# A change to a kernel

A Trainium2 kernel in raw Bass. Each change is traced through the code before it is run; then its result is given, and at the end why.

## The inputs

From the reference program:

~~~python
kernel_name = 'mk_adj_resnorm_d4_adj_r2_419e8f'
~~~

The reference program's inputs, by name, type and shape:

~~~text
x: float32 [64, 128, 256]
adj: float32 [64, 128, 128]
nodemask: bool [64, 128]
L0_gnn_W_qkv: float32 [256, 1536]
L0_gnn_W_out: float32 [512, 256]
L0_gnn_b_out: float32 [256]
L1_gnn_W1: float32 [512, 256]
L1_gnn_b1: float32 [512]
L1_gnn_gamma: float32 [512]
L1_gnn_beta: float32 [512]
L1_gnn_W2: float32 [256, 512]
L1_gnn_b2: float32 [256]
L2_gnn_Wv: float32 [256, 256]
L2_gnn_bv: float32 [256]
L2_gnn_aw: float32 [512, 1]
L2_gnn_ab: float32 [1]
L2_gnn_Wk: float32 [3, 256, 256]
L2_gnn_bk: float32 [3, 256]
L3_gnn_W: float32 [256, 512]
~~~

## The kernel

This version passes the check below. Parts that the changes do not touch are left out, as marked.

~~~python
from contextlib import ExitStack
import concourse.bass as bass
from concourse import mybir
F32 = mybir.dt.float32
F32R = mybir.dt.float32r
BF16 = mybir.dt.bfloat16
U8 = mybir.dt.uint8
ALU = mybir.AluOpType
ACT = mybir.ActivationFunctionType
AX_X = mybir.AxisListType.X
AX_XY = mybir.AxisListType.XY
P = 128
# ... lines 13 to 21 left out
def gnn_stack_kernel(nc, x, adj, nodemask, W_qkv, W_out, b_out, W1, b1, gamma, beta, W2, b2,
                     Wv, bv, aw, ab, Wk, bk, W3, out):
    NG, N, D = x.shape
    G = 2
    ITERS = NG // G
    DC = D // P
# ... lines 28 to 36 left out
    with ctx:
# ... lines 38 to 85 left out
        aT = pair("aT", [P, G, P])
# ... lines 87 to 92 left out
        xT0 = pair("xT0", [P, DC, G, P])
# ... lines 94 to 100 left out
        ys0 = at("ys0", [P, G, D])
        ysb = at("ysb", [P, G, D])
        x1 = at("x1", [P, G, D])
        x2 = at("x2", [P, G, D])
# ... lines 105 to 116 left out
        yv = at("yv", [P, G, D])
        yT = pair("yT", [P, G, D])
# ... lines 119 to 136 left out
        NORM0, NORMH, NORM1, NORM2, NORM3 = range(5)
        st = at("st", [P, 5, G, 6])
# ... lines 139 to 166 left out
        PS = ctx.enter_context(nc.psum_tensor("PS", [P, 8, 512], F32))
        bA, bB, bD, bC, bE, bP, bQ, bR = range(8)
        def sem(name):
            return ctx.enter_context(nc.semaphore(name))
        ld_wqkv, ld_wout, ld_w1, ld_w2, ld_w3, ld_wk, ld_vec, ld_mask, ld_gb = (
            sem(n) for n in ("ld_wqkv", "ld_wout", "ld_w1", "ld_w2", "ld_w3", "ld_wk", "ld_vec", "ld_mask", "ld_gb"))
        ident_ok = sem("ident_ok")
        pool_const = sem("pool_const")
        set_flat = sem("set_flat")
        set_maskf = sem("set_maskf")
        set_beta = sem("set_beta")
        set_prod = sem("set_prod")
        set_wji = sem("set_wji")
        set_pe = sem("set_pe")
        set_copy = sem("set_copy")
        set_hi = sem("set_hi")
        set_lo = sem("set_lo")
        set_small = sem("set_small")
        x_in, a_in, m_in, y_out = (sem(n) for n in ("x_in", "a_in", "m_in", "y_out"))
        (pe_adjT, pe_xT0, pe_qk, pe_D, pe_v, pe_vo, pe_DHT, pe_AT, pe_S, pe_PT, pe_PV, pe_OT, pe_y0) = (
            sem("pe_" + n) for n in ("adjT", "xT0", "qk", "D", "v", "vo", "DHT", "AT", "S", "PT", "PV", "OT", "y0"))
        (act_adjT, act_xT0, act_gate, act_qk, act_v, act_vo, act_DHT, act_AT, act_exp, act_PT, act_OT,
         act_gT, act_adjTb, act_mrow, act_mbc) = (
            sem("act_" + n) for n in ("adjT", "xT0", "gate", "qk", "v", "vo", "DHT", "AT", "exp", "PT", "OT",
                                        "gT", "adjTb", "mrow", "mbc"))
        (dve_xT0, dve_HT, dve_wone, dve_m33, dve_Be, dve_Dn, dve_DH, dve_vo, dve_sub, dve_O, dve_OT, dve_y0, dve_mv0,
         dve_deg, dve_x1) = (sem("dve_" + n) for n in ("xT0", "HT", "wone", "m33", "Be", "Dn", "DH", "vo", "sub", "O", "OT", "y0",
                                                "mv0", "deg", "x1"))
        (pool_resid0, pool_BHT, pool_gate, pool_gT, pool_rs0) = (
            sem("pool_" + n) for n in ("resid0", "BHT", "gate", "gT", "rs0"))
        (pe_ax, pe_h, pe_hT, pe_y1, pe_xT2, pe_Z01, pe_Z2, pe_si, pe_T1, pe_T2, pe_xT3, pe_Z3, pe_T3) = (
            sem("pe_" + n) for n in ("ax", "h", "hT", "y1", "xT2", "Z01", "Z2", "si", "T1", "T2", "xT3", "Z3", "T3"))
        (act_ax, act_relu, act_hT, act_xT2, act_Z01, act_Z2, act_E, act_Y, act_xT3, act_za, act_zb,
         act_u, act_aT, act_x1, act_al) = (
            sem("act_" + n) for n in ("ax", "relu", "hT", "xT2", "Z01", "Z2", "E", "Y", "xT3", "za", "zb", "u",
                                        "aT", "x1", "al"))
        (dve_ax, dve_hb, dve_mvh, dve_hT, dve_mv1, dve_xT2, dve_Z2, dve_sj, dve_al, dve_Y, dve_Yl, dve_o2,
         dve_mv2, dve_xT3, dve_zb, dve_o3, dve_mv3, dve_hn, dve_x2, dve_x3,
         dve_alw) = (
# ... lines 206 to 223 stand in the diff
            splits.append((raw[:, c, :, 0:2, :].rearrange("p h t d -> p t h d"), wqk[0][:, c], wqk[1][:, c], None,
                           (ld_wqkv, 16)))
        for c in range(DC):
            splits.append((raw[:, c, :, 2, :], wvo[0][:, c, 0:INNER].rearrange("p (h d) -> p h d", h=HEADS),
                           wvo[1][:, c, 0:INNER].rearrange("p (h d) -> p h d", h=HEADS), None, (ld_wqkv, 16)))
        SET_WVT, SET_W2T, SET_W1, SET_W3, SET_WVO, SET_BW, SET_MASK = 1, 2, 3, 4, 5, 6, 7
        FIRST_FROM_PSUM = len(splits)
        for c in range(DC):
            splits.append((PS[:, 2 + c, :], w1t[0][:, c], w1t[1][:, c], None, (set_pe, SET_W1)))
# ... lines 233 to 255 left out
        def set_up_done(eng):
            eng.wait_ge(set_hi, N_SPLITS)
            eng.wait_ge(set_lo, N_SPLITS)
            eng.wait_ge(set_copy, N_COPIES)
            eng.wait_ge(set_small, N_SMALL)
            eng.wait_ge(pool_const, 13)
        dve_past, pool_past = sem("dve_past"), sem("pool_past")
        def settle(eng):
            eng.sem_inc(dve_past if eng is nc.vector else pool_past, 1)
        block = ctx.enter_context(nc.Block())
        @block.sync
        def _(sp):
# ... lines 268 to 288 left out
            def store_group(j):
                sp.wait_ge(pool_out, j * G + G)
# ... lines 291 to 302 left out
        def _(pe):
# ... lines 304 to 346 left out
                                     start=(k == 0), stop=(k == HC - 1))
                last.then_inc(set_pe, 1)
                pe.wait_ge(set_maskf, 1)
                pe.transpose(PS[:, bA, 0:NG], maskf[:], ident[0:NG, 0:NG]).then_inc(set_pe, 1)
            def adjT_(i, j):
                pe.wait_ge(a_in, i * 16 + 16)
                if j is not None:
                    pe.wait_ge(dve_o2, j * G + 1)
# ... lines 355 to 367 stand in the diff
                bank = (bC, bD)[k % 2]
                if k == 0:
                    pe.wait_ge(act_xT0, i + 1)
                    pe.wait_ge(dve_xT0, i + 1)
                    pe.wait_ge(dve_O, i * G)
                if k == 1:
                    pe.wait_ge(dve_y0, i * G)
                if k >= 2:
                    pe.wait_ge(act_qk, i * 4 + k - 1)
                for m in range(2 * k, 2 * k + 2):
                    t, h = m // 4, 2 * (m % 4)
                    for c in range(DC):
                        last = mm3(PS[:, bank, (m % 2) * G * P:(m % 2 + 1) * G * P],
                                   both(wqk, A, c, t, slice(h, h + 2)), both(xT0, A, c),
                                   start=(c == 0), stop=(c == DC - 1))
                last.then_inc(pe_qk, 1)
            def D_(i):
                pe.wait_ge(act_adjT, i + 1)
# ... lines 386 to 391 left out
            def v_(i, g):
                bv_, bo_ = ((bB, bD), (bE, bC))[g]
                for c in range(DC):
                    last = mm3(PS[:, bv_, :], both(xT0, A, c, g), both(wvo, A, c, slice(0, INNER)),
# ... lines 396 to 398 left out
                for c in range(DC):
                    last = mm3(PS[:, bo_, 0:D], both(xT0, A, c, g), both(wvo, A, c, slice(INNER, INNER + D)),
# ... lines 401 to 413 left out
            def S_(i, t):
# ... lines 415 to 419 left out
                banks = ((bB, bD), (bC, bE))[t]
# ... lines 421 to 432 left out
            def PT_(i, t):
                pe.wait_ge(act_exp, i * G + t + 1)
                for h in range(HEADS):
                    last = pe.transpose(PS[:, (bB, bD)[h // 4], (h % 4) * P:(h % 4 + 1) * P], prob[:, t, h, :],
                                        ident[:])
                last.then_inc(pe_PT, 1)
            def PV_(i, t):
# ... lines 440 to 443 left out
                for slot in range(HEADS):
                    h = 2 * (slot % 4) + slot // 4
                    last = pe.matmul(PS[:, (bC, bE)[h // 4], (h % 4) * VX:(h % 4 + 1) * VX], probT[:, slot, :],
                                     vext[:, t, h, :], start=True, stop=True)
                last.then_inc(pe_PV, 1)
            def OT_(i, t, j):
                pe.wait_ge(dve_O, i * G + t + 1)
                if t == 0 and j is not None:
                    pe.wait_ge(act_E, j * 2 * G + 2 * G)
                for k in range(IC):
                    last = pe.transpose(PS[:, bP, k * P:(k + 1) * P], osb[:, 2 * k:2 * k + 2, :], ident[:])
                last.then_inc(pe_OT, 1)
            def W_(i, t):
                pe.wait_ge(act_OT, i * G + t + 1)
                pe.wait_ge(dve_OT, i * G + t + 1)
                if t == 0:
                    pe.wait_ge(pool_gT, i + 1)
                dst = PS[:, (bB, bD)[t], 0:D]
# ... lines 462 to 468 stand in the diff
                    last = pe.matmul(PS[:, (bP, bA)[g], c * P:(c + 1) * P], x1[:, g, c * P:(c + 1) * P], AT[:, g, :],
                                     start=True, stop=True)
                last.then_inc(pe_ax, 1)
            def h_(j, g):
                pe.wait_ge(act_ax, j * G + g + 1)
                pe.wait_ge(dve_ax, j * G + g + 1)
                for c in range(DC):
                    last = mm3(PS[:, (bR, bP)[g], :], both(axT, A, g, c), both(w1t, A, c),
                               start=(c == 0), stop=(c == DC - 1))
                last.then_inc(pe_h, 1)
            def hT_(j, g):
# ... lines 480 to 486 left out
            def y1_(j, g):
# ... lines 488 to 493 left out
            def xT_(j, src, ready, done):
                pe.wait_ge(ready, j * G + G)
                for c in range(DC):
                    for g in range(G):
                        last = pe.transpose(PS[:, bR, (c * G + g) * P:(c * G + g + 1) * P],
                                            src[:, g, c * P:(c + 1) * P], ident[:])
                last.then_inc(done, 1)
            def Z_(j, g, i):
# ... lines 502 to 504 left out
                elif i is not None:
# ... lines 506 to 515 left out
                pe.wait_ge(act_Z01, j * G + 1)
                for c in range(DC):
                    last = mm3(PS[:, bP, 0:G * P], both(wi, A, c), both(xT2, A, c), start=(c == 0), stop=(c == DC - 1))
                last.then_inc(pe_si, 1)
            def T1_(j, g):
                pe.wait_ge(dve_al, j + 1)
                pe.wait_ge(act_Z2, j * G + g + 1)
                pe.wait_ge(dve_Z2, j * G + g + 1)
                pe.wait_ge(act_Z01, j * G + g + 1)
# ... lines 525 to 531 stand in the diff
                pe.wait_ge(dve_xT3, j + 1)
                for c in range(DC):
                    last = mm3(PS[:, (bP, bA)[g], :], both(xT2, A, c, g), both(w3t, A, c),
                               start=(c == 0), stop=(c == DC - 1))
                last.then_inc(pe_Z3, 1)
            def T3_(j, g):
                pe.wait_ge(pool_aT, j + 1)
                pe.wait_ge(act_za, j * G + g + 1)
                pe.wait_ge(act_zb, j * G + g + 1)
                pe.wait_ge(dve_zb, j * G + g + 1)
                mm3(PS[:, (bQ, bE)[g], 0:D], both(aT, A, g), both(zb, A, g)).then_inc(pe_T3, 1)
            def group(i, j, n):
                F, B, L = i is not None, j is not None, n is not None
# ... lines 545 to 553 left out
                if B:
                    hT_(j, 0)
                    hT_(j, 1)
# ... lines 557 to 559 left out
                if B:
                    y1_(j, 0)
                    y1_(j, 1)
# ... lines 563 to 565 left out
                if B:
                    xT_(j, x2, dve_x2, pe_xT2)
                if F:
                    S_(i, 1)
                if B:
                    Z_(j, 0, i)
                if F:
                    PT_(i, 0)
                if B:
                    Z_(j, 1, i)
# ... lines 576 to 579 left out
                if B:
                    T1_(j, 0)
                    T1_(j, 1)
                if F:
                    OT_(i, 0, j)
                    PV_(i, 1)
                if B:
                    T2_(j, 0)
                    T2_(j, 1)
# ... lines 589 to 598 stand in the diff
                    qk_(n, 0)
                if B:
                    Z3_(j, 0)
# ... lines 602 to 614 stand in the diff
            group(0, None, 1)
            group(1, 0, 2)
            with pe.Fori(1, ITERS - 2) as j:
                group(j + 1, j, j + 2)
            group(ITERS - 1, ITERS - 2, None)
            group(None, ITERS - 1, None)
        @block.scalar
        def _(act):
            act.dma_start(mask8[:], nodemask).then_inc(ld_mask, 16)
# ... lines 624 to 633 left out
            copy = ACT.Copy
            def set_up():
                def move(dst, src, n):
                    act.wait_ge(set_pe, n)
                    act.activation(dst, src, copy).then_inc(set_copy, 1)
                for n, (src, hi, lo, factor, (ready, value)) in enumerate(splits):
# ... lines 640 to 643 left out
                    if factor is None:
                        act.activation(hi, src, copy).then_inc(set_hi, 1)
                    else:
                        act.wait_ge(ld_gb, 32)
                        act.activation(hi, src, copy, scale=factor).then_inc(set_hi, 1)
                move(bw_bc[:], PS[:, bR, 0:D], SET_BW)
                move(mask33[:], PS[:, bA, 0:NG], SET_MASK)
            def adjT_(i):
                act.wait_ge(pe_adjT, i + 1)
                act.wait_ge(act_adjTb, i)
# ... lines 654 to 660 stand in the diff
                act.activation(gate[:], adjT[:], ACT.Exp, scale=-1.0).then_inc(act_gate, 1)
            def mask_(i):
                act.wait_ge(m_in, i * 16 + 16)
                act.wait_ge(pe_S, i * G)
                act.wait_ge(pool_gate, i)
                for dst, a in ((mrow_l, 0), (mrow_r, 2)):
                    act.activation(dst[:].rearrange("p g n -> p (g n)"), mask_bc8[:], ACT.Identity,
                                   bias=mask_ab[:, a + 1:a + 2], scale=mask_ab[:, a:a + 1]).then_inc(act_mrow, 1)
                act.activation(mbc[:], mask_bc8[:], copy).then_inc(act_mbc, 1)
            def gT_(i):
                act.wait_ge(pool_gate, i + 1)
                act.activation(gT[0][:], gate[:], copy).then_inc(act_gT, 1)
            def carry(i):
                act.wait_ge(dve_al, i)
                act.wait_ge(pool_aT, i)
                act.activation(adjTb[:], adjT[:], copy).then_inc(act_adjTb, 1)
            def qk_(i, k):
                act.wait_ge(pe_qk, i * 4 + k + 1)
                act.activation(qk[:, 2 * k:2 * k + 2].rearrange("p m g n -> p (m g n)"),
                               PS[:, (bC, bD)[k % 2], :], copy).then_inc(act_qk, 1)
            def v_(i, g):
                bv_, bo_ = ((bB, bD), (bE, bC))[g]
                act.wait_ge(pe_v, i * G + g + 1)
                act.activation(vext[:, g, :, 0:DH], PS[:, bv_, :].rearrange("p (h d) -> p h d", h=HEADS), copy)\
# ... lines 685 to 687 left out
                act.activation(vo[0][:, g, :], PS[:, bo_, 0:D], copy, scale=m33[:, g:g + 1]).then_inc(act_vo, 1)
            def DHT_(i):
                act.wait_ge(pe_DHT, i + 1)
                act.activation(DHT[:].rearrange("p g n -> p (g n)"), PS[:, bA, 0:G * P], copy).then_inc(act_DHT, 1)
            def AT_(i):
                act.wait_ge(pe_AT, i + 1)
                act.activation(AT[:].rearrange("p g n -> p (g n)"), PS[:, bA, 0:G * P], copy).then_inc(act_AT, 1)
# ... lines 695 to 697 left out
            def PT_(i, t):
                act.wait_ge(pe_PT, i * G + t + 1)
                act.activation(probT[:].rearrange("p (b k) n -> p b (k n)", b=2), PS[:, bB:bD + 1, :], copy)\
                    .then_inc(act_PT, 1)
            def OT_(i, t):
                act.wait_ge(pe_OT, i * G + t + 1)
                act.activation(oT[0][:, t].rearrange("p k n -> p (k n)"), PS[:, bP, :], copy).then_inc(act_OT, 1)
            def u_(j, g):
                act.wait_ge(dve_Dn, j + 1)
                act.activation(resid[:, g], bw_bc[:], copy, scale=rA[:, g:g + 1]).then_inc(act_u, 1)
            def x1_(j, g):
                act.wait_ge(dve_x1, j * G + g + 1)
                act.activation(x1_twice[:, g], x1[:, g], copy, scale=2.0).then_inc(act_x1, 1)
            def aT_(j):
                act.wait_ge(pe_T3, j * G)
                act.wait_ge(act_adjTb, j + 1)
                act.activation(aT[0][:], adjTb[:], copy).then_inc(act_aT, 1)
            def ax_(j, g):
                act.wait_ge(pe_ax, j * G + g + 1)
                act.activation(axT[0][:, g].rearrange("p c n -> p (c n)"), PS[:, (bP, bA)[g], 0:D], copy)\
                    .then_inc(act_ax, 1)
# ... lines 719 to 721 left out
            def hT_(j, g):
                act.wait_ge(pe_hT, j * G + g + 1)
                act.activation(hT[0][:, g].rearrange("p k n -> p (k n)"), PS[:, (bQ, bR)[g], :], copy)\
                    .then_inc(act_hT, 1)
            def xT_(j, pe_done, done):
                act.wait_ge(pe_done, j + 1)
                act.activation(xT2[0][:].rearrange("p c g n -> p (c g n)"), PS[:, bR, :], copy).then_inc(done, 1)
            def Z01_(j, g):
                act.wait_ge(pe_Z01, j * G + g + 1)
                act.activation(z01[:, g].rearrange("p t d -> p (t d)"), PS[:, (bP, bR)[g], :], copy)\
                    .then_inc(act_Z01, 1)
            def Z2_(j, g):
                act.wait_ge(pe_Z2, j * G + g + 1)
                act.wait_ge(dve_sj, j * G + g + 1)
                act.activation(z2[0][:, g, 0:D], PS[:, (bQ, bA)[g], 0:D], copy).then_inc(act_Z2, 1)
            def E_(j, g):
                act.wait_ge(pe_si, j + 1)
                act.wait_ge(dve_sj, j * G + g + 1)
                src = PS[:, bP, g * P:(g + 1) * P]
                act.activation(e1[:, g], src, ACT.Exp, bias=sj[:, g, 0:1]).then_inc(act_E, 1)
                act.activation(e2[:, g], src, ACT.Exp, bias=sj[:, g, 1:2], scale=SLOPE).then_inc(act_E, 1)
            def al_(j):
                act.wait_ge(dve_alw, j + 1)
                act.activation(alT[0][:], al[:], copy).then_inc(act_al, 1)
            def Y_(j, g):
                act.wait_ge(dve_Y, j * G + g + 1)
                act.activation(yT[0][:, g], yv[:, g], copy).then_inc(act_Y, 1)
            def Z3_(j, g):
                act.wait_ge(pe_Z3, j * G + g + 1)
                act.activation(zb[0][:, g], PS[:, (bP, bA)[g], D:2 * D], copy).then_inc(act_zb, 1)
                act.activation(za[:, g], PS[:, (bP, bA)[g], 0:D], copy).then_inc(act_za, 1)
            def group(i, j, n):
                F, B, L = i is not None, j is not None, n is not None
# ... lines 755 to 768 left out
                if B:
                    aT_(j)
                    hT_(j, 0)
                if F:
                    DHT_(i)
                if B:
                    hT_(j, 1)
# ... lines 776 to 779 left out
                if B:
                    xT_(j, pe_xT2, act_xT2)
# ... lines 782 to 789 left out
                if B:
# ... lines 791 to 793 left out
                    Z01_(j, 1)
                    al_(j)
                if F:
                    PT_(i, 1)
                    OT_(i, 0)
                if B:
                    Y_(j, 0)
                    Y_(j, 1)
                if F:
# ... lines 803 to 810 stand in the diff
                    qk_(n, 0)
                if B:
                    Z3_(j, 0)
                    Z3_(j, 1)
                if F:
                    x1_(i, 0)
                    ax_(i, 0)
                if L:
                    qk_(n, 1)
                if F:
                    ax_(i, 1)
                    x1_(i, 1)
# ... lines 823 to 832 left out
        def _(dve):
            def f32(t):
                return t.bitcast(F32)
            def set_up():
# ... lines 837 to 844 left out
                def gate_vectors():
# ... lines 846 to 850 left out
                    dve.tensor_reduce(wji[:], prod[:], AX_X, ALU.add).then_inc(set_wji, 1)
# ... lines 852 to 854 left out
                    dve.tensor_reduce(bsum[:], bprod[:], AX_XY, ALU.add).then_inc(set_small, 1)
                    dve.wait_ge(set_small, 1)
                    dve.tensor_tensor(gate_c[:], bsum[:], ab_bc[:], ALU.add).then_inc(set_small, 1)
                    dve.tensor_reduce(bk_bc[:], bk_raw[:].rearrange("p k d -> p d k"), AX_X, ALU.add).then_inc(set_small, 1)
                for n, (src, hi, lo, factor, (ready, value)) in enumerate(splits):
# ... lines 860 to 862 left out
                        gate_vectors()
                    dve.wait_ge(set_hi, n + 1)
                    dve.wait_ge(ready, value)
                    if factor is None:
                        dve.tensor_tensor(lo, src, f32(hi), ALU.subtract).then_inc(set_lo, 1)
                    else:
                        dve.scalar_tensor_tensor(lo, src, factor, f32(hi), ALU.mult, ALU.subtract).then_inc(set_lo, 1)
            def low_part(lo, src, hi, hi_ready, value, done):
# ... lines 871 to 877 stand in the diff
                dve.wait_ge(scale_ready, value)
                dve.tensor_scalar(dst, src, mv[:, n, g, 0:1], rs[:, n, g, 1:2], ALU.subtract, ALU.mult)\
                    .then_inc(done, 1)
# ... lines 881 to 887 stand in the diff
                    dve.tensor_scalar(HT[:], adjT[:], 0.0, None, ALU.not_equal).then_inc(dve_HT, 1)
                    dve.tensor_copy(wone[:, :, 0:1], adjT[:, :, 0:1]).then_inc(dve_wone, 1)
                    dve.tensor_copy(m33[:], mask33[:, bass.ds(i * G, G)]).then_inc(dve_m33, 1)
                def counts():
                    dve.wait_ge(dve_HT, i + 1)
                    step.done(dve.tensor_reduce(cnt[:], HT[:], AX_X, ALU.add))
                    step.done(dve.tensor_scalar(cnt[:], cnt[:], 1.0, None, ALU.max))
                    dve.reciprocal(Be[:], cnt[:]).then_inc(dve_Be, 1)
                    dve.wait_ge(a_in, i * 16 + 16)
                    dve.tensor_reduce(degf[:], adj_in[:], AX_X, ALU.add).then_inc(dve_deg, 1)
                def Dn_():
                    dve.wait_ge(pe_D, i + 1)
                    step.done(dve.tensor_copy(dcol[:].rearrange("p g t -> p (g t)"), PS[:, bA, 0:2 * G]))
                    dve.tensor_scalar(dpos[:], dcol[:, :, 0], 0.0, None, ALU.is_gt).then_inc(dve_fstep, 1)
                    step.n += 1
                    step.done(dve.tensor_scalar(dsafe[:], dcol[:, :, 0], TINY, None, ALU.max))
                    step.done(dve.reciprocal(drec[:], dsafe[:]))
                    step.done(dve.tensor_tensor(Dn[:], drec[:], dpos[:], ALU.mult))
# ... lines 906 to 910 left out
                def vo_(g):
                    dve.wait_ge(act_vo, i * G + g + 1)
                    dve.scalar_tensor_tensor(vo[1][:, g], PS[:, (bD, bC)[g], 0:D], m33[:, g:g + 1], f32(vo[0][:, g]),
                                             ALU.mult, ALU.subtract).then_inc(dve_vo, 1)
                def scores(t):
                    dve.wait_ge(pe_S, i * G + t + 1)
                    return (PS[:, bB:bD + 1, :], PS[:, bC:bE + 1, :])[t].rearrange("p b (h n) -> p b h n", n=P)
                def max_(t):
                    s = scores(t)
                    step.done(dve.tensor_reduce(m8[:, t].rearrange("p (b h) -> p b h", b=2), s, AX_X, ALU.max))
                def sub_(t):
                    s = scores(t)
                    m = m8[:, t].rearrange("p (b h) -> p b h", b=2).unsqueeze(3).to_broadcast([P, 2, HEADS // 2, P])
                    dve.tensor_tensor(prob[:, t].rearrange("p (b h) n -> p b h n", b=2), s, m, ALU.subtract)\
                        .then_inc(dve_sub, 1)
                def O_(t):
                    dve.wait_ge(pe_PV, i * G + t + 1)
                    o = PS[:, bC:bE + 1, 0:HEADS // 2 * VX].rearrange("p b (h d) -> p b h d", d=VX)
                    step.done(dve.reciprocal(rl[:, t], o[:, :, :, DH]))
                    dve.tensor_tensor(osb[:].rearrange("p (b h) d -> p b h d", b=2), o[:, :, :, 0:DH],
                                      rl[:, t].unsqueeze(3).to_broadcast([P, 2, HEADS // 2, DH]), ALU.mult)\
                        .then_inc(dve_O, 1)
# ... lines 933 to 947 stand in the diff
                    low_part(axT[1][:, g].rearrange("p c n -> p (c n)"), PS[:, (bP, bA)[g], 0:D],
                             axT[0][:, g].rearrange("p c n -> p (c n)"), act_ax, j * G + g + 1, dve_ax)
                def hb_(g):
                    dve.wait_ge(pe_h, j * G + g + 1)
                    dve.tensor_tensor(hid[:, g], PS[:, (bR, bP)[g], :], b1_bc[:], ALU.add).then_inc(dve_hb, 1)
                def hstats_(g):
                    dve.wait_ge(act_relu, j * G + g + 1)
                    stats(step, hid[:, g], NORMH, g, dve_mvh)
                def hn_(g):
                    normalise(hid[:, g], hid[:, g], NORMH, g, pool_rsh, j * G + g + 1, dve_hn)
                def hT_(g):
                    low_part(hT[1][:, g].rearrange("p k n -> p (k n)"), PS[:, (bQ, bR)[g], :],
                             hT[0][:, g].rearrange("p k n -> p (k n)"), act_hT, j * G + g + 1, dve_hT)
                def y1_(g):
                    dve.wait_ge(pe_y1, j * G + g + 1)
                    dve.wait_ge(pool_resid1, j * G + g + 1)
                    dve.wait_ge(pool_out, j * G)
                    step.done(dve.tensor_tensor(ysb[:, g], PS[:, (bP, bQ)[g], 0:D], resid[:, g], ALU.add))
                    stats(step, ysb[:, g], NORM1, g, dve_mv1)
                def x2_(g):
                    normalise(x2[:, g], ysb[:, g], NORM1, g, pool_rs1, j * G + g + 1, dve_x2)
                def xT_(hi_ready, done):
                    low_part(xT2[1][:].rearrange("p c g n -> p (c g n)"), PS[:, bR, :],
                             xT2[0][:].rearrange("p c g n -> p (c g n)"), hi_ready, j + 1, done)
                def Z_(g):
                    s = PS[:, (bQ, bA)[g], D:D + 1]
                    dve.wait_ge(pe_Z2, j * G + g + 1)
                    step.done(dve.tensor_tensor(sj[:, g, 0:1], s, gate_c[:], ALU.add))
                    dve.tensor_scalar(sj[:, g, 1:2], sj[:, g, 0:1], SLOPE, None, ALU.mult).then_inc(dve_sj, 1)
                def z2_(g):
                    low_part(z2[1][:, g, 0:D], PS[:, (bQ, bA)[g], 0:D], z2[0][:, g, 0:D], act_Z2, j * G + g + 1,
                             dve_Z2)
                def al_():
                    dve.wait_ge(act_E, j * 2 * G + 2 * G)
                    step.done(dve.tensor_tensor(al[:], e1[:], e2[:], ALU.max))
                    dve.wait_ge(act_adjTb, j + 1)
                    dve.tensor_tensor(al[:], al[:], adjTb[:], ALU.mult).then_inc(dve_alw, 1)
                def all_():
                    dve.wait_ge(act_al, j + 1)
                    dve.wait_ge(dve_alw, j + 1)
                    dve.tensor_tensor(alT[1][:], al[:], f32(alT[0][:]), ALU.subtract).then_inc(dve_al, 1)
                def den_():
                    dve.wait_ge(pe_T1, j * G + G)
                    step.done(dve.tensor_scalar(den[:], PS[:, bQ:bR + 1, D], DEN_EPS, None, ALU.add))
                    step.done(dve.reciprocal(rden[:], den[:]))
                def Y_(g):
                    dve.wait_ge(act_Z01, j * G + g + 1)
                    b = (bQ, bR)[g]
# ... lines 996 to 1011 stand in the diff
                    step.done(dve.tensor_scalar(degb[:], degf[:], DEG_EPS, None, ALU.max))
                    step.done(dve.reciprocal(degb[:], degb[:]))
                def zb_(g):
                    dve.wait_ge(act_za, j * G + g + 1)
                    low_part(zb[1][:, g], PS[:, (bP, bA)[g], D:2 * D], zb[0][:, g], act_zb, j * G + g + 1, dve_zb)
                def o3_(g):
                    dve.wait_ge(pe_T3, j * G + g + 1)
                    dve.scalar_tensor_tensor(ysb[:, g], PS[:, (bQ, bE)[g], 0:D], degb[:, g:g + 1], za[:, g],
                                             ALU.mult, ALU.add).then_inc(dve_o3, 1)
# ... lines 1021 to 1034 stand in the diff
                if F:
                    incidence()
                if B:
                    hb_(1)
                    hstats_(0)
                    hstats_(1)
                    hn_(0)
                    hn_(1)
                if F:
                    Dn_()
                    vo_(0)
                if B:
                    hT_(0)
                    deg_()
                if F:
                    counts()
                if B:
                    hT_(1)
                if F:
                    vo_(1)
                if B:
                    y1_(0)
                    y1_(1)
                    x2_(0)
                    x2_(1)
                if F:
                    max_(0)
                if B:
                    xT_(act_xT2, dve_xT2)
                if F:
                    sub_(0)
                    max_(1)
                    sub_(1)
                if B:
                    Z_(0)
                    z2_(0)
                    Z_(1)
                    al_()
                    z2_(1)
                    all_()
                if F:
                    O_(0)
                if B:
                    den_()
                    Y_(0)
                    Y_(1)
# ... lines 1081 to 1108 stand in the diff
                    zb_(1)
                    o3_(0)
                if F:
                    back(i)[1](0)
                    back(i)[1](1)
                if B:
                    o3_(1)
                if F:
                    assert fstep.n == DVE_FSTEPS, fstep.n
                if B:
                    assert bstep.n == DVE_BSTEPS, bstep.n
# ... lines 1120 to 1129 left out
        def _(pool):
            def set_up():
# ... lines 1132 to 1151 left out
                for base in (0, DH):
                    for col, first in enumerate((BIG, -BIG, 0.0, 1.0)):
                        last = pool.memset(mask_ab[base:base + 1, col:col + 1], first)
                    last.then_inc(pool_const, 1)
            def scale(step, n, g, ready, value):
                pool.wait_ge(ready, value)
                step.done(pool.tensor_tensor(rs[:, n, g, 0:1], mv[:, n, g, 1:2], eps_c[:], ALU.add))
                return pool.tensor_tensor(rs[:, n, g, 1:2], rs[:, n, g, 0:1], mhalf[:], ALU.pow)
            def front(i):
                step = Steps(pool, pool_fstep, i, POOL_FSTEPS)
                def operator():
                    pool.wait_ge(dve_Be, i + 1)
                    settle(pool)
                    for g in range(G):
                        pool.tensor_scalar(BHT[:, g], HT[:, g], Be[:, g:g + 1], None, ALU.mult)\
                            .then_inc(pool_BHT, 1)
                def resid_():
                    pool.wait_ge(x_in, i * 16 + 16)
                    pool.tensor_tensor(ys0[:], xin[:], bout_bc[:].unsqueeze(1).to_broadcast([P, G, D]), ALU.add)\
                        .then_inc(pool_resid0, 1)
                def gate_():
                    pool.wait_ge(act_gate, i + 1)
                    pool.wait_ge(act_mbc, i + 1)
                    flat = gate[:].rearrange("p g n -> p (g n)")
                    step.done(pool.tensor_tensor(gate[:], gate[:], adjT[:], ALU.add))
                    pool.tensor_tensor(flat, flat, mbc[:], ALU.mult).then_inc(pool_gate, 1)
                def gT_():
                    pool.wait_ge(act_gT, i + 1)
                    pool.tensor_tensor(gT[1][:], gate[:], gT[0][:].bitcast(F32), ALU.subtract).then_inc(pool_gT, 1)
                def rs0_(t):
                    scale(step, NORM0, t, dve_mv0, i * G + t + 1).then_inc(pool_rs0, 1)
                return step, operator, resid_, gate_, gT_, rs0_
            def back(j):
                step = Steps(pool, pool_bstep, j, POOL_BSTEPS)
                def resid_(g):
                    pool.wait_ge(act_u, j * G + g + 1)
                    step.done(pool.tensor_tensor(resid[:, g], resid[:, g], b2_bc[:], ALU.add))
                    pool.wait_ge(act_x1, j * G + g + 1)
                    pool.tensor_tensor(resid[:, g], resid[:, g], x1_twice[:, g], ALU.add).then_inc(pool_resid1, 1)
                def rsh_(g):
                    scale(step, NORMH, g, dve_mvh, j * G + g + 1).then_inc(pool_rsh, 1)
                def rs1_(g):
                    scale(step, NORM1, g, dve_mv1, j * G + g + 1).then_inc(pool_rs1, 1)
                def rs2_(g):
                    scale(step, NORM2, g, dve_mv2, j * G + g + 1).then_inc(pool_rs2, 1)
                def out_(g):
                    step.done(scale(step, NORM3, g, dve_mv3, j * G + g + 1))
                    if g == 0:
                        pool.wait_ge(y_out, j * 16)
                    settle(pool)
                    pool.tensor_scalar(xout[:, g], ysb[:, g], mv[:, NORM3, g, 0:1], rs[:, NORM3, g, 1:2],
                                       ALU.subtract, ALU.mult).then_inc(pool_out, 1)
                def aT_():
                    pool.wait_ge(act_aT, j + 1)
                    pool.tensor_tensor(aT[1][:], adjTb[:], aT[0][:].bitcast(F32), ALU.subtract).then_inc(pool_aT, 1)
# ... lines 1207 to 1219 stand in the diff
                    resid_(0)
                    resid_(1)
                if F:
                    operator()
                    gate_()
                if B:
                    rs1_(0)
                    rs1_(1)
                if F:
                    gT_()
                    fresid_()
                if B:
# ... lines 1232 to 1237 stand in the diff
                    rs0_(0)
                    rs0_(1)
                if B:
                    out_(0)
                    out_(1)
                if F:
                    assert fstep.n == POOL_FSTEPS, fstep.n
                if B:
                    assert bstep.n == POOL_BSTEPS, bstep.n
# ... lines 1247 to 1276 left out
~~~

## The check

Each version is built for the chip and then run in the instruction-level simulator with its race detector on. The run must end, and the outputs must be finite and agree with the reference within bounds. A version can fail by a data race, a semaphore race, a deadlock, NaN or inf, wrong values, a read of memory that it has not written, or a refusal by the build. The simulator fills memory that was never written with NaN and refuses most reads of bytes that still belong to an earlier tile.

## Change 1, to the kernel above

~~~diff
--- before.py
+++ after.py
@@ -206,18 +206,22 @@
             sem("dve_" + n) for n in ("ax", "hb", "mvh", "hT", "mv1", "xT2", "Z2", "sj", "al", "Y", "Yl", "o2",
                                       "mv2", "xT3", "zb", "o3", "mv3", "hn", "x2", "x3",
                                       "alw"))
-        (pool_resid1, pool_rsh, pool_rs1, pool_rs2, pool_aT, pool_z0, pool_out) = (
-            sem("pool_" + n) for n in ("resid1", "rsh", "rs1", "rs2", "aT", "z0", "out"))
+        (pool_resid1, pool_rsh, pool_rs1, pool_rs2, pool_aT, pool_z0, pool_Yl, pool_out) = (
+            sem("pool_" + n) for n in ("resid1", "rsh", "rs1", "rs2", "aT", "z0", "Yl", "out"))
         dve_fstep, dve_bstep, pool_fstep, pool_bstep = (
             sem(n) for n in ("dve_fstep", "dve_bstep", "pool_fstep", "pool_bstep"))
         DVE_FSTEPS, DVE_BSTEPS, POOL_FSTEPS, POOL_BSTEPS = 7 + 3 * G, 5 + 8 * G, 1 + G, 6 * G
         class Steps:
             def __init__(self, eng, counter, i, per_group):
                 self.eng, self.counter, self.i, self.per_group, self.n = eng, counter, i, per_group, 0
-            def done(self, ins):
+            def count(self, ins):
                 self.n += 1
                 ins.then_inc(self.counter, 1)
-                self.eng.wait_ge(self.counter, self.i * self.per_group + self.n)
+                return self.n
+            def wait(self, n):
+                self.eng.wait_ge(self.counter, self.i * self.per_group + n)
+            def done(self, ins):
+                self.wait(self.count(ins))
         raw = wqkv_raw
         splits = []
         for c in range(DC):
@@ -355,13 +359,12 @@
                 for g in range(G):
                     last = pe.transpose(PS[:, bA, g * P:(g + 1) * P], adj_in[:, g, :], ident[:])
                 last.then_inc(pe_adjT, 1)
-            def xT0_(i, first):
+            def xT0_(i):
                 pe.wait_ge(x_in, i * 16 + 16)
-                if not first:
-                    pe.wait_ge(dve_y0, (i - 1) * G + 1)
+                pe.wait_ge(dve_O, i * G)
                 for c in range(DC):
                     for g in range(G):
-                        last = pe.transpose(PS[:, bB, (c * G + g) * P:(c * G + g + 1) * P],
+                        last = pe.transpose(PS[:, bE, (c * G + g) * P:(c * G + g + 1) * P],
                                             xin[:, g, c * P:(c + 1) * P], ident[:])
                 last.then_inc(pe_xT0, 1)
             def qk_(i, k):
@@ -462,7 +465,9 @@
                 for k in range(IC):
                     mm3(dst, both(oT, A, t, k), both(wout, A, k), start=(k == 0), stop=False)
                 mm3(dst, both(gT, A, t), both(vo, A, t), start=False, stop=True).then_inc(pe_y0, 1)
-            def ax_(j, g):
+            def ax_(j, g, n):
+                if g == 1 and n is not None:
+                    pe.wait_ge(act_adjT, n + 1)
                 pe.wait_ge(dve_x1, j * G + g + 1)
                 pe.wait_ge(act_AT, j + 1)
                 for c in range(DC):
@@ -525,7 +530,7 @@
                 mm3(PS[:, (bQ, bR)[g], 0:D + 2], both(alT, A, g), both(z2, A, g)).then_inc(pe_T1, 1)
             def T2_(j, g):
                 pe.wait_ge(act_Y, j * G + g + 1)
-                pe.wait_ge(dve_Yl, j * G + g + 1)
+                pe.wait_ge((dve_Yl, pool_Yl)[g], j + 1)
                 mm3(PS[:, (bA, bQ)[g], 0:D], both(alT, A, g), both(yT, A, g)).then_inc(pe_T2, 1)
             def Z3_(j, g):
                 pe.wait_ge(act_xT3, j + 1)
@@ -589,10 +594,12 @@
                 if F:
                     OT_(i, 1, j)
                     W_(i, 0)
+                if L:
+                    xT0_(n)
+                if F:
                     W_(i, 1)
                 if L:
                     adjT_(n, j)
-                    xT0_(n, not F)
                 if B:
                     xT_(j, x3, dve_x3, pe_xT3)
                 if L:
@@ -602,13 +609,13 @@
                     Z3_(j, 1)
                     T3_(j, 0)
                 if F:
-                    ax_(i, 0)
+                    ax_(i, 0, n)
                 if L:
                     qk_(n, 1)
                 if B:
                     T3_(j, 1)
                 if F:
-                    ax_(i, 1)
+                    ax_(i, 1, n)
             set_up()
             set_up_done(pe)
             group(None, None, 0)
@@ -654,7 +661,7 @@
                 act.activation(adjT[:].rearrange("p g n -> p (g n)"), PS[:, bA, 0:G * P], copy).then_inc(act_adjT, 1)
             def xT0_(i):
                 act.wait_ge(pe_xT0, i + 1)
-                act.activation(xT0[0][:].rearrange("p c g n -> p (c g n)"), PS[:, bB, :], copy).then_inc(act_xT0, 1)
+                act.activation(xT0[0][:].rearrange("p c g n -> p (c g n)"), PS[:, bE, :], copy).then_inc(act_xT0, 1)
             def gate_(i):
                 act.wait_ge(act_adjT, i + 1)
                 act.wait_ge(pool_gT, i)
@@ -803,8 +810,8 @@
                     carry(i)
                     OT_(i, 1)
                 if L:
+                    xT0_(n)
                     adjT_(n)
-                    xT0_(n)
                 if B:
                     xT_(j, pe_xT3, act_xT3)
                 if L:
@@ -871,7 +878,9 @@
                 dve.wait_ge(hi_ready, value)
                 dve.tensor_tensor(lo, src, f32(hi), ALU.subtract).then_inc(done, 1)
             def stats(step, src, n, g, done):
-                step.done(dve.bn_stats(st[:, n, g], src))
+                aggregate(step, step.count(dve.bn_stats(st[:, n, g], src)), n, g, done)
+            def aggregate(step, counted, n, g, done):
+                step.wait(counted)
                 settle(dve)
                 dve.bn_aggr(mv[:, n, g], st[:, n, g]).then_inc(done, 1)
             def normalise(dst, src, n, g, scale_ready, value, done):
@@ -881,7 +890,7 @@
             def front(i):
                 step = Steps(dve, dve_fstep, i, DVE_FSTEPS)
                 def xT0_():
-                    low_part(xT0[1][:].rearrange("p c g n -> p (c g n)"), PS[:, bB, :],
+                    low_part(xT0[1][:].rearrange("p c g n -> p (c g n)"), PS[:, bE, :],
                              xT0[0][:].rearrange("p c g n -> p (c g n)"), act_xT0, i + 1, dve_xT0)
                 def incidence():
                     dve.wait_ge(act_adjT, i + 1)
@@ -933,15 +942,19 @@
                 def OT_(t):
                     low_part(oT[1][:, t].rearrange("p k n -> p (k n)"), PS[:, bP, :],
                              oT[0][:, t].rearrange("p k n -> p (k n)"), act_OT, i * G + t + 1, dve_OT)
+                counted = {}
                 def y0_(t):
                     dve.wait_ge(pe_y0, i * G + t + 1)
                     dve.wait_ge(pool_resid0, i + 1)
                     dve.tensor_tensor(ys0[:, t], PS[:, (bB, bD)[t], 0:D], ys0[:, t], ALU.add).then_inc(dve_y0, 1)
+                def bn0_(t):
                     dve.wait_ge(dve_y0, i * G + t + 1)
-                    stats(step, ys0[:, t], NORM0, t, dve_mv0)
+                    counted[t] = step.count(dve.bn_stats(st[:, NORM0, t], ys0[:, t]))
+                def mv0_(t):
+                    aggregate(step, counted[t], NORM0, t, dve_mv0)
                 def x1_(t):
                     normalise(x1[:, t], ys0[:, t], NORM0, t, pool_rs0, i * G + t + 1, dve_x1)
-                return step, xT0_, incidence, counts, Dn_, vo_, max_, sub_, O_, OT_, y0_, x1_
+                return step, xT0_, incidence, counts, Dn_, vo_, max_, sub_, O_, OT_, y0_, bn0_, mv0_, x1_
             def back(j):
                 step = Steps(dve, dve_bstep, j, DVE_BSTEPS)
                 def ax_(g):
@@ -996,16 +1009,23 @@
                     dve.scalar_tensor_tensor(yv[:, g], PS[:, b, 0:D], rden[:, g:g + 1], z01[:, g, 1], ALU.mult,
                                              ALU.add)\
                         .then_inc(dve_Y, 1)
-                def Yl_(g):
-                    low_part(yT[1][:, g], yv[:, g], yT[0][:, g], act_Y, j * G + g + 1, dve_Yl)
+                def Yl_():
+                    low_part(yT[1][:, 0], yv[:, 0], yT[0][:, 0], act_Y, j * G + 1, dve_Yl)
+                counted = {}
                 def o2_(g):
                     dve.wait_ge(pe_T2, j * G + g + 1)
                     dve.wait_ge(pool_z0, j * G + g + 1)
                     dve.scalar_tensor_tensor(ysb[:, g], PS[:, (bA, bQ)[g], 0:D], rden[:, g:g + 1], z01[:, g, 0],
                                              ALU.mult, ALU.add).then_inc(dve_o2, 1)
+                def y2_(g):
                     dve.wait_ge(dve_o2, j * G + g + 1)
-                    step.done(dve.scalar_tensor_tensor(ysb[:, g], ysb[:, g], 0.0, x2[:, g], ALU.max, ALU.add))
-                    stats(step, ysb[:, g], NORM2, g, dve_mv2)
+                    counted[g] = step.count(
+                        dve.scalar_tensor_tensor(ysb[:, g], ysb[:, g], 0.0, x2[:, g], ALU.max, ALU.add))
+                def bn2_(g):
+                    step.wait(counted[g])
+                    counted[g] = step.count(dve.bn_stats(st[:, NORM2, g], ysb[:, g]))
+                def mv2_(g):
+                    aggregate(step, counted[g], NORM2, g, dve_mv2)
                 def x3_(g):
                     normalise(x3[:, g], ysb[:, g], NORM2, g, pool_rs2, j * G + g + 1, dve_x3)
                 def deg_():
@@ -1021,14 +1041,14 @@
                     dve.wait_ge(dve_o3, j * G + g + 1)
                     step.done(dve.scalar_tensor_tensor(ysb[:, g], ysb[:, g], 0.0, x3[:, g], ALU.max, ALU.add))
                     stats(step, ysb[:, g], NORM3, g, dve_mv3)
-                return (step, ax_, hb_, hstats_, hn_, hT_, y1_, x2_, xT_, Z_, z2_, al_, all_, den_, Y_, Yl_, o2_, x3_, deg_, zb_,
+                return (step, ax_, hb_, hstats_, hn_, hT_, y1_, x2_, xT_, Z_, z2_, al_, all_, den_, Y_, Yl_, o2_, y2_, bn2_, mv2_, x3_, deg_, zb_,
                         o3_)
             def group(i, j, n):
                 F, B, L = i is not None, j is not None, n is not None
                 if F:
-                    fstep, _, incidence, counts, Dn_, vo_, max_, sub_, O_, fOT_, y0_, x1_ = front(i)
-                if B:
-                    (bstep, ax_, hb_, hstats_, hn_, hT_, y1_, x2_, xT_, Z_, z2_, al_, all_, den_, Y_, Yl_, o2_, x3_, deg_, zb_,
+                    fstep, _, incidence, counts, Dn_, vo_, max_, sub_, O_, fOT_, y0_, bn0_, mv0_, x1_ = front(i)
+                if B:
+                    (bstep, ax_, hb_, hstats_, hn_, hT_, y1_, x2_, xT_, Z_, z2_, al_, all_, den_, Y_, Yl_, o2_, y2_, bn2_, mv2_, x3_, deg_, zb_,
                      o3_) = back(j)
                 if B:
                     hb_(0)
@@ -1081,28 +1101,39 @@
                 if F:
                     fOT_(0)
                 if B:
-                    Yl_(0)
-                    Yl_(1)
+                    Yl_()
                 if F:
                     O_(1)
                 if B:
                     o2_(0)
+                    o2_(1)
+                    y2_(0)
                 if F:
                     fOT_(1)
                 if B:
-                    o2_(1)
+                    y2_(1)
+                    bn2_(0)
+                    bn2_(1)
+                    mv2_(0)
+                    mv2_(1)
+                if F:
+                    y0_(0)
+                    bn0_(0)
+                if B:
                     x3_(0)
-                if F:
-                    y0_(0)
-                if B:
-                    x3_(1)
                 if L:
                     front(n)[1]()
                 if B:
+                    x3_(1)
+                if F:
+                    mv0_(0)
+                if B:
                     xT_(act_xT3, dve_xT3)
                 if F:
                     y0_(1)
                     x1_(0)
+                    bn0_(1)
+                    mv0_(1)
                     x1_(1)
                 if B:
                     zb_(0)
@@ -1207,13 +1238,17 @@
                 def z0_(g):
                     pool.wait_ge(act_Z01, j * G + g + 1)
                     pool.tensor_tensor(z01[:, g, 0], z01[:, g, 0], bk_bc[:], ALU.add).then_inc(pool_z0, 1)
-                return step, resid_, rsh_, rs1_, rs2_, out_, aT_, z0_
+                def Yl_():
+                    pool.wait_ge(act_Y, j * G + 2)
+                    pool.tensor_tensor(yT[1][:, 1], yv[:, 1], yT[0][:, 1].bitcast(F32), ALU.subtract)\
+                        .then_inc(pool_Yl, 1)
+                return step, resid_, rsh_, rs1_, rs2_, out_, aT_, z0_, Yl_
             def group(i, j, n):
                 F, B = i is not None, j is not None
                 if F:
                     fstep, operator, fresid_, gate_, gT_, rs0_ = front(i)
                 if B:
-                    bstep, resid_, rsh_, rs1_, rs2_, out_, aT_, z0_ = back(j)
+                    bstep, resid_, rsh_, rs1_, rs2_, out_, aT_, z0_, Yl_ = back(j)
                 if B:
                     rsh_(0)
                     rsh_(1)
@@ -1232,6 +1267,7 @@
                     aT_()
                     z0_(0)
                     z0_(1)
+                    Yl_()
                     rs2_(0)
                     rs2_(1)
                 if F:
~~~

### Trace

1. The diff, in order.
- New semaphore `pool_Yl`; `Steps` split into `count`, `wait`, `done`.
- PE `xT0_`: bank bB becomes bE, and its wait becomes `dve_O, i * G`. ACT and DVE `xT0_` read bE.
- PE `ax_` gains `n` and a wait on `act_adjT` for g=1.
- PE `T2_` waits for `dve_Yl` (g=0) or `pool_Yl` (g=1) at j+1.
- PE order: `xT0_(n)` moves before `W_(i, 1)`. ACT order: `xT0_(n)` comes before `adjT_(n)`.
- DVE: `stats` split into `bn_stats` and `aggregate`; `y0_` into `y0_/bn0_/mv0_`; `o2_` into `o2_/y2_/bn2_/mv2_`; `Yl_` handles g=0 only; issue order changed.
- Pool: new `Yl_` for g=1 after `z0_(1)`.

2. `Steps`. `done` is wait(count(ins)), as before. Front count: two in `counts`, five in `Dn_`, then G each from `max_`, `O_` and `bn0_`, giving 7+3G = 13, which matches `DVE_FSTEPS`. Back: per g, hstats 1, y1 2, Z 1, y2 1, bn2 1, o3 2, making 8G; al 1, den 2, deg 2 make 5. Both asserts hold.

3. Could a wait be met by a wrong increment, now that two counted instructions are open? Say `y2_(0)` counts c and `y2_(1)` c+1. `bn2_(0)` waits c, `bn2_(1)` waits c+1, `mv2_(0)` waits c+2, `mv2_(1)` waits c+3. All increments of `dve_bstep` come from VectorE, whose queue the Trainium skill's PSUM page describes as strict FIFO, so value c means the first c are done. `mv0_(t)` has only one count open. Each reader therefore waits for its own producer, and `settle(dve)` still stands before `bn_aggr`.

4. Bank bE before `xT0_(n)`. Its users in group i are v, `S_(i, 1)` and PV, the last read by `O_(t)`. With n = i+1, the wait is `dve_O >= (i+1)*G`, the value after `O_(1)`. For n=0 it is 0; `set_up_done(pe)` has already waited for all hi, lo and copy reads of set-up banks. For n=1 it is 2; in the loop j=1, n=3 it is 6; for the last n=ITERS-1 it is (ITERS-1)*2. T3 of an earlier group wrote bE before this group's PE writes there, so it is no closer than before.

5. Bank bE after `xT0_(n)`: `T3_(j, 1)` writes it in the same group. Does it wait for both readers? `qk_(n, 0)` is ahead of it on PE with `act_xT0, i + 1` and `dve_xT0, i + 1` (its i is n). Closed; without L there is no xT0.

6. Bank bB lost the wait `dve_y0, (i - 1) * G + 1`. The next writer is `v_(n, 0)`. `qk_(n, 1)` ahead of it waits `dve_y0, i * G` with i=n, which means both `y0_` reads of group n-1 are finished. bB and bD are both covered. `qk_(n, 0)` on bC has its own `dve_O` wait.

7. Bank bA, after the ACT swap. Formerly `act_xT0` implied that `adjT_(n)` had read bA; now it does not. The writers after `adjT_(n, j)` are `Z3_(j, 1)` and `ax_(i, 1)`. Z3 waits `act_xT3, j + 1`; on ACT, `adjT_(n)` stands before `xT_(j, pe_xT3, act_xT3)`, and ACT is FIFO. In group(0, None, 1) there is no Z3; there `ax_(0, 1, 1)` waits `act_adjT >= 2`, exactly adjT of n=1. In group(None, None, 0) neither follows, and `D_` waits for `act_adjT` later. Both writers are guarded.

8. `xT0` buffers. ACT overwrites `xT0[0]` after `pe_xT0`; the previous readers on PE, the last of them v of group i, are earlier there, where matmuls complete in program order. DVE writes `xT0[1]` after `act_xT0`. Nothing in W reads xT0.

9. Pool `Yl_`. It reads `yv[:, 1]` and `yT[0][:, 1]` after `act_Y >= j*G+2`; ACT `Y_(j, 1)` itself waited for `dve_Y`, so both inputs are written. Operands are SBUF only, with the bitcast form that Pool `gT_` uses, so Pool's lack of PSUM access does not matter. WAR on `yT[1][:, 1]`: T2 of j-1 is followed by `o2_(1)` waiting `pe_T2`, then on DVE by `Y_` of j, then ACT, then Pool. WAR on yv: the next `Y_(1)` on DVE follows `o2_(1)`, which waits for `pe_T2(1)`, which waited for `pool_Yl`. `dve_Yl` and `pool_Yl` each rise by one per group, so j+1 is right at j=0 (1) and at j=ITERS-1 (ITERS).

10. Deadlock, middle group.
- Pool reaches `Yl_` after `z0_(1)`, which `o2_` needed already; the extra wait is on ACT `Y_`, ahead of `carry` on ACT.
- PE passes T2, then `OT_(i, 1)` (needs `O_(1)`, ahead of `o2_(0)` on DVE), `W_(i, 0)`, then `xT0_(n)`, whose `dve_O` value is the one `OT_(i, 1)` needed.
- ACT does `OT_(i, 1)`, then `xT0_(n)`, then `adjT_(n)`.
- DVE does `o2_(0)`, `o2_(1)`, `y2_(0)`, `fOT_(1)`, which releases `W_(i, 1)`; of PE, `y0_(0)` needs only `W_(i, 0)`.
- DVE `xT0_` waits `act_xT0`, whose PE part is before `W_(i, 1)`. Then `x3_(1)` waits for `rs2_(1)`, which follows `mv2_(1)`, already issued.
- PE `xT_(j, x3)` waits for x3(1), after `adjT_`, whose `dve_o2` is met. DVE `xT_` follows, then `y0_(1)`.
- `x1_(0)` waits for `rs0_(0)`, and Pool gets `dve_mv0` from `mv0_(0)`, issued earlier; `rs2_` is done before it.
No cycle shows. The load of xin sits in left-out sync lines; the printed resources it frees on, `pe_xT0` and `pool_resid0` of group i, precede this point anyway.

11. Bank bP: `OT_(i, 1)` overwrites it after `dve_O` 2; on DVE `fOT_(0)` still precedes `O_(1)`, and it waits `act_OT`. Kept. ys0: the next `resid_` on Pool follows `operator`, waiting `dve_Be`, after `x1_(1)` on DVE. Kept.

12. Python names: the DVE and Pool return tuples match their unpackings; `front(n)[1]` is still `xT0_`, and `back(i)[1]` still `ax_`. `aggregate` exists before any call. In the loop `n + 1` is an expression like the other waits.

13. Values: `bn0_(1)` after `x1_(0)` touches other slices of st; the arithmetic is the same, only the engine of one subtraction changes.

14. Forecast: no fault was found on the printed lines. The riskiest access is PE overwriting bA once ACT reads adjT later; `pe.wait_ge(act_adjT, n + 1)` closes it for `ax_`, and `act_xT3` for Z3. The remaining doubt is in the left-out sync and v lines. The version should pass.

Verdict before the run: it passes the check (chance of passing: 87 in 100).

### Result

The version passed the check.

## Why change 1 passed

A near version failed with a data race:

~~~text
PsumBankConflict: PSUM bank conflict (core 0): PE WRITE(PS) and the earlier Activation READ(PS) both use PSUM bank 0, partitions 0-31, and nothing orders them: the earlier instruction is Activation instruction #61 and engine PE is only synchronized with Activation instructions through #60.
Prior Instruction I-1982 : ACT Activation wait:S[act_adjTb]>=1 out=[dt.float32@adjT_87_set:[[256, 128], [1, 256]]] in=[dt.float32@PS_set:[[4096, 128], [1, 256]], 0, 1, 0] func=ActivationFunctionType.Copy  update:S[act_adjT]++1
[cut]
~~~

From that version to this one:

~~~diff
--- before.py
+++ after.py
@@ -466,5 +466,7 @@
                     mm3(dst, both(oT, A, t, k), both(wout, A, k), start=(k == 0), stop=False)
                 mm3(dst, both(gT, A, t), both(vo, A, t), start=False, stop=True).then_inc(pe_y0, 1)
-            def ax_(j, g):
+            def ax_(j, g, n):
+                if g == 1 and n is not None:
+                    pe.wait_ge(act_adjT, n + 1)
                 pe.wait_ge(dve_x1, j * G + g + 1)
                 pe.wait_ge(act_AT, j + 1)
@@ -608,5 +610,5 @@
                     T3_(j, 0)
                 if F:
-                    ax_(i, 0)
+                    ax_(i, 0, n)
                 if L:
                     qk_(n, 1)
@@ -614,5 +616,5 @@
                     T3_(j, 1)
                 if F:
-                    ax_(i, 1)
+                    ax_(i, 1, n)
             set_up()
             set_up_done(pe)
~~~

The weak place is bank bA (0) after ACT's order became `xT0_(n)` then `adjT_(n)`. In the starting kernel ACT read adjT first, so PE's wait `pe.wait_ge(act_xT0, i + 1)` in `qk_(n, 0)` also covered the adjT read of bA. After the swap it covers only xT0.

`ax_(i, 1, n)` writes `PS[:, (bP, bA)[g], ...]` with g=1. In group(0, None, 1) there is no `Z3_`, so no `act_xT3` wait covers it. `pe.wait_ge(act_adjT, n + 1)`, here 2, orders it. In groups with B, `act_xT3` already stands behind adjT on ACT.

The near version lacks just that wait. Its message shows the ACT read of `PS` into adjT with `wait:S[act_adjTb]>=1`, which is `adjT_(1)`. PE was synchronized through #60, likely the xT0 copy, and the read is #61. The PE write is not named; it is likely `ax_(0, 1)`.

The deciding rule is in the message: PE and ACT may not use one bank and quadrant unordered. The Trainium skill's PSUM page says the same, and that hardware raises `PSUM_COLLISION` when the two accesses overlap in time. Whether they would overlap on a chip was not run.

The trace in hindsight. Step 7 decided it: it saw that `act_xT0` no longer implies the adjT read, found group(0, None, 1) without Z3, and named the wait for 2. The near version's message confirms that hazard. 

Steps 3, 7 and 11 infer completion from strict FIFO queues, an inference the skill page does not spell out; the pass agrees with it for the simulator only. Step 4 could not see the waits in the left-out lines of `S_`, and step 10 left the xin load to unseen sync lines; the pass settles both in the simulator.

To carry over. When two reads on one engine are swapped, list each wait elsewhere that covered both through the later one, and check the next writer of each PSUM bank in the prologue groups too, where optional blocks and their waits are absent.
